# A change to a kernel

A Trainium2 kernel in raw Bass for eight cores. Each change is traced through the code before it is run; then its result is given, and at the end why.

## The inputs

From the reference program:

~~~python
kernel_name = 'mk_adj_preln_d1_adj_r2_b5b278'
_drawn_inputs = setup_inputs
def setup_inputs(seed: int=0):
    np.random.seed(seed)
    _w = jnp.asarray
    def _rec_inputs():
        import jax
        import jax.numpy as jnp
        _gk = jax.random.key(seed)
        x = -0.0001538 + 1 * jax.random.normal(jax.random.fold_in(_gk, 1), (8, 1024, 384), jnp.float32)
        _a = jax.random.bernoulli(jax.random.fold_in(_gk, 2), 0.00195312, (8, 1024, 1024))
        _af = _a.astype(jnp.float32)
        _af = _af * jax.random.uniform(jax.random.fold_in(_gk, 3), (8, 1024, 1024), jnp.float32, 0.05, 0.999992)
        adj = _af
        return (x, adj)
    x, adj = _rec_inputs()
    def _L0_gnn_setup():
        import jax, jax.numpy as jnp
        import numpy as np
        B, N, D, H = (8, 512, 384, 12)
        HD = D // H
        def _split_heads(x):
            b, n, _ = x.shape
            return x.reshape(b, n, H, HD).transpose(0, 2, 1, 3)
        key = jax.random.key(seed)
        ks = jax.random.split(key, 10)
        input_graph = jax.random.normal(ks[0], (B, N, D), dtype=jnp.float32)
        u = jax.random.uniform(ks[1], (B, N, N), dtype=jnp.float32)
        keep = jax.random.uniform(ks[2], (B, N, N)) < 0.15
        adj = jnp.where(keep, u, 0.0)
        s = 1.0 / np.sqrt(D)
        Wq = jax.random.normal(ks[3], (D, D), dtype=jnp.float32) * s
        bq = jnp.zeros((D,), dtype=jnp.float32)
        Wk = jax.random.normal(ks[4], (D, D), dtype=jnp.float32) * s
        bk = jnp.zeros((D,), dtype=jnp.float32)
        Wv = jax.random.normal(ks[5], (D, D), dtype=jnp.float32) * s
        bv = jnp.zeros((D,), dtype=jnp.float32)
        beta = jnp.asarray(0.1, dtype=jnp.float32)
        return {'input_graph': input_graph, 'adj': adj, 'Wq': Wq, 'bq': bq, 'Wk': Wk, 'bk': bk, 'Wv': Wv, 'bv': bv, 'beta': beta}
    _L0_gnn_all = _L0_gnn_setup()
    _L0_gnn_in = {k: v for k, v in _L0_gnn_all.items() if k in ('Wq', 'bq', 'Wk', 'bk', 'Wv', 'bv', 'beta')}
    del _L0_gnn_all
    return {'x': x, 'adj': adj, 'L0_gnn_Wq': _L0_gnn_in['Wq'], 'L0_gnn_bq': _L0_gnn_in['bq'], 'L0_gnn_Wk': _L0_gnn_in['Wk'], 'L0_gnn_bk': _L0_gnn_in['bk'], 'L0_gnn_Wv': _L0_gnn_in['Wv'], 'L0_gnn_bv': _L0_gnn_in['bv'], 'L0_gnn_beta': _L0_gnn_in['beta']}
def setup_inputs(seed=0):
    import zlib
    import numpy as np
    out = dict(_drawn_inputs(seed))
    spreads = {'L0_gnn_bq': (0.0, 0.776), 'L0_gnn_bk': (0.0, 0.8), 'L0_gnn_bv': (0.0, 0.1)}
    factors = {}
    for name, (base, spread) in spreads.items():
        noise = np.random.default_rng([zlib.crc32(name.encode()), seed]).standard_normal(out[name].shape)
        drawn = base * np.exp(spread * noise) if base else spread * noise
        out[name] = jnp.asarray(drawn.astype(out[name].dtype))
    for name, factor in factors.items():
        out[name] = (out[name] * factor).astype(out[name].dtype)
    return out
~~~

## The kernel

This version passes the check below. Parts that the changes do not touch are left out, as marked.

~~~python
import math
from contextlib import ExitStack
import concourse.bass as bass
from concourse import mybir
B, N, D, H = 8, 1024, 384, 12
HD = D // H
P = 128
NT = N // P
KC = D // P
GH = P // HD
NG = H // GH
CW = 512
NHALF = N // CW
TPH = CW // P
EPS = 1e-5
SCALE = 1.0 / math.sqrt(HD)
MASKED = 9.0e15
BIG = 3.0e38
TERMS = ((0, 0), (1, 0), (0, 1))
SK = len(TERMS) * HD
PAIR = 2
PAIRS = NT // PAIR
S_SLOTS = 2
P_SLOTS = 4
T_SLOTS = 2 * GH
UNITS = H * NT
PAIR_UNITS = PAIR * H
GROUP_UNITS = PAIR * GH
GROUPS = UNITS // GROUP_UNITS
BLOCKS = 2 * KC * NHALF
K_BLOCKS = KC * NHALF
LAST_UNITS = UNITS - GROUP_UNITS
ROUND = 4
ROUNDS = UNITS // ROUND
WEIGH_FROM = 3
T_BANKS = 3
K0, K1, Q0, Q1 = range(4)
BLOCK_ORDER = ((K0, 0), (Q0, 0), (K0, 1), (Q0, 1), (K1, 0), (K1, 1), (K0, 2), (K1, 2), (Q0, 2),
               (Q1, 0), (Q1, 1), (Q1, 2))
FIRST_OF_HALF1 = BLOCK_ORDER.index((K1, 0))
TURN_DURING = BLOCK_ORDER.index((Q0, 1))
LOW_LAST = (0, 2, 1)
FIRST_TILES = 2
W_PIECES = ((0, 1), (1, KC))
ADD_FROM = (0, 1, 2, 4, 5, GROUPS - 1)
LATE_V = 2
EARLY_BLOCKS = BLOCKS - KC
STD_TILES = ((0, 2), (2, TPH), (TPH, NT))
WARM_UP = 12
WARM_AFTER = (0, 7)
X_TILES = ((0, 1), (1, 2), (2, 3), (3, TPH), (TPH, 6), (6, NT))
DMA = 16
STACKED = DMA * len(TERMS)
DVE_MASKS = 2
def piece(c):
    return 0 if c == 0 else 1
def unit(u):
    pair, r = divmod(u, PAIR_UNITS)
    h, s = divmod(r, PAIR)
    if u >= LAST_UNITS:
        s, j = divmod(u - LAST_UNITS, GH)
        h = H - GH + j
    return PAIR * pair + s, h, s
def turned_to(u):
    t, h, s = unit(u)
    return (t // PAIR * H + h) % T_SLOTS, s
def visit(q):
    w = q - WEIGH_FROM
    return divmod(w, 2) if 0 <= w < 2 * (GROUPS - 1) else None
def finished(q):
    n, half = divmod(q - WEIGH_FROM, 2)
    return n if half == 1 and 0 <= n < GROUPS - 1 else None
def turned_order():
    order = []
    def turn(u, half):
        if 0 <= u < UNITS:
            order.append((u, half))
# ... lines 78 to 98 left out
        here[b] = turned
    return banks, last
T_BANK, T_BEFORE = turned_order()
def gnn_layer_kernel(nc, x, adj, Wq, bq, Wk, bk, Wv, bv, beta, out):
    fp32, f32r = mybir.dt.float32, mybir.dt.float32r
    ALU, ACT = mybir.AluOpType, mybir.ActivationFunctionType
    x_t = x.rearrange("(t p) d -> p t d", p=P)
    ctx = ExitStack()
    with ctx:
        def sb(name, shape, where=ctx):
            return where.enter_context(nc.sbuf_tensor(name, shape, fp32))
        def bank(name, banks=1):
            return ctx.enter_context(nc.psum_tensor(name, [P, banks, CW], fp32))
        def sem(name):
            return ctx.enter_context(nc.semaphore(name))
        ident = sb("ident", [P, P])
# ... lines 115 to 117 left out
        nbeta = sb("nbeta", [P, 1])
# ... lines 119 to 122 left out
        adj_t = sb("adj_t", [P, N])
        mask = [sb(f"mask{i}", [P, N]) for i in range(2 * PAIR)]
        adj_early = mask[DVE_MASKS:2 * DVE_MASKS]
# ... lines 126 to 130 left out
        x_res = sb("x_res", [P, PAIR, D])
        xb = sb("xb", [P, NT, D])
# ... lines 133 to 137 left out
            wk = sb("wk", [P, 2, KC, D], early)
            k_stage = [sb("k_stage0", [P, 2, N], early)]
            hT0 = sb("hT0", [P, 2, KC, TPH, P], early)
            wv = sb("wv", [P, 2, KC, D], early)
# ... lines 142 to 144 left out
            wq = sb("wq", [P, 2, KC, D], early)
            k_stage += [sb("k_stage2", [P, 2, N], early)]
        q_stage = xb[:].rearrange("p t d -> p (t d)").rearrange("p (c s n) -> p c s n", s=2, c=KC)
        with ExitStack() as units:
            prob = [sb(f"prob{i}", [P, N], units) for i in range(P_SLOTS)]
            pT = [sb(f"pT{i}", [P, NT, PAIR, P], units) for i in range(T_SLOTS)]
        pT = pT[:4] + pT[-1:] + pT[4:-1]
        def stage(s, c, part):
            return k_stage[c][:, part, CW * s:CW * (s + 1)] if s < Q0 else q_stage[:, c, part]
        def h_half(part, i, half):
            return (hT0, hT1)[half][:, part, i]
        def h_tile(part, t):
            return (hT0, hT1)[t // TPH][:, part, :, t % TPH]
        ps_s = bank("ps_s", 2 * S_SLOTS)
        ps_t = [bank(f"ps_t{i}") for i in range(T_BANKS)]
        ps_o = bank("ps_o")
        ps_h = (*ps_t, ps_o)
        ps_v = (ps_o, ps_t[2])
        def kq_bank(m):
            return ps_s[:, m % 4] if m < EARLY_BLOCKS else ps_o[:, 0]
        x_ld = [sem(f"x_ld{i}") for i in range(len(X_TILES))]
        wk_ld, wq_ld = ([sem(f"{n}_ld{i}") for i in range(len(W_PIECES))] for n in ("wk", "wq"))
        wv_ld = sem("wv_ld")
        b_ld, bv_ld, beta_ld = sem("b_ld"), sem("bv_ld"), sem("beta_ld")
        b_mm, b_moved = sem("b_mm"), sem("b_moved")
        c_set = sem("c_set")
        c_neg = sem("c_neg")
        bn_done = sem("bn_done")
        mv_done = sem("mv_done")
        ve_done = sem("ve_done")
        rstd_done = sem("rstd_done")
        xn_done = sem("xn_done")
        ht_mm = sem("ht_mm")
        h_hi, h_lo = sem("h_hi"), sem("h_lo")
        wk_hi, wk_lo, wk_last_lo = sem("wk_hi"), sem("wk_lo"), sem("wk_last_lo")
        wq_hi, wq_lo = sem("wq_hi"), sem("wq_lo")
        wv_hi, wv_lo = sem("wv_hi"), sem("wv_lo")
        kq_mm = sem("kq_mm")
        kq_hi, kq_lo = sem("kq_hi"), sem("kq_lo")
        st_k = [[sem(f"st_k{c}{j}") for j in range(GH)] for c in range(KC)]
        st_q0 = [[sem(f"st_q0{c}{j}") for j in range(GH)] for c in range(KC)]
# ... lines 186 to 188 left out
        adj_early_ld, adj_ld = sem("adj_early_ld"), sem("adj_ld")
        m_set = sem("m_set")
        m_part = sem("m_part")
        m_done = sem("m_done")
# ... lines 193 to 206 left out
        xr_ld = sem("xr_ld")
        out_st = sem("out_st")
        block = ctx.enter_context(nc.Block())
        def stack_q0(queue, c, j):
            for g, (_, b) in enumerate(TERMS):
                queue.dma_start(qs[HD * g:HD * (g + 1), GH * c + j, :],
                                stage(Q0, c, b)[HD * j:HD * (j + 1)]).then_inc(st_q0[c][j], DMA)
        @block.sync
        def _(sp):
            def load_x(i):
                tiles = slice(*X_TILES[i])
                sp.dma_start(xb[:, tiles, :], x_t[:, tiles, :]).then_inc(x_ld[i], DMA)
            def load_w(i, src, ld, n):
                cols = slice(P * W_PIECES[n][0], P * W_PIECES[n][1])
                sp.dma_start(w_raw[i][:, :, cols], src.rearrange("(c p) n -> p c n", p=P)[:, :, cols]).then_inc(ld, DMA)
            for i in range(4):
                load_x(i)
            load_w(0, Wk, wk_ld[0], 0)
            load_w(1, Wq, wq_ld[0], 0)
            for i, src in enumerate((bk, bq)):
                sp.dma_start(b_rows[KC * i:KC * (i + 1), :], src.rearrange("(c p) -> c p", p=P)).then_inc(b_ld, DMA)
            load_x(4)
            load_x(5)
            load_w(0, Wk, wk_ld[1], 1)
            load_w(1, Wq, wq_ld[1], 1)
            sp.dma_start(w_raw[2][:], Wv.rearrange("(c p) n -> p c n", p=P)).then_inc(wv_ld, DMA)
            sp.dma_start(nbeta[:], beta.rearrange("(o n) -> o n", o=1).to_broadcast([P, 1])).then_inc(beta_ld, DMA)
            for t in range(DVE_MASKS):
                sp.dma_start(adj_early[t][:], adj[P * t:P * (t + 1), :]).then_inc(adj_early_ld, DMA)
            sp.dma_start(b_v[:], bv.rearrange("(o n) -> o n", o=1).to_broadcast([P, D])).then_inc(bv_ld, DMA)
            def stack_k(c, j):
                for g, (a, _) in enumerate(TERMS):
                    sp.dma_start(ks[HD * g:HD * (g + 1), GH * c + j, :],
                                 k_stage[c][HD * j:HD * (j + 1), a]).then_inc(st_k[c][j], DMA)
            for c in range(KC):
                sp.wait_ge(kq_lo, BLOCK_ORDER.index((K1, c)) + 1)
                for j in range(GH):
                    stack_k(c, j)
            sp.wait_ge(kq_lo, BLOCK_ORDER.index((Q0, KC - 1)) + 1)
            for j in range(GH):
                stack_q0(sp, KC - 1, j)
            def stack_q1(j):
                for g, (_, b) in enumerate(TERMS):
                    sp.dma_start(qs[HD * g:HD * (g + 1), j::GH, :],
                                 q_stage[HD * j:HD * (j + 1), :, b]).then_inc(st_q1[j], DMA)
            def rows(a, pair):
                return a[PAIR * P * pair:PAIR * P * (pair + 1), :].rearrange("(s p) d -> p s d", p=P)
            for pair in range(PAIRS):
                if pair >= 1:
                    sp.wait_ge(out_st, DMA * pair)
                sp.dma_start(x_res[:], rows(x, pair)).then_inc(xr_ld, DMA)
                if pair == 1:
                    for j in range(GH):
                        sp.wait_ge(qk_done, PAIR_UNITS * pair + PAIR * (H - GH + j + 1))
                        if j == 0:
                            sp.wait_ge(kq_lo, BLOCKS)
                        stack_q1(j)
                if pair == PAIRS - 1:
                    sp.wait_ge(res_done, GROUPS - 1)
                    sp.dma_start(rows(out, pair)[:, :, 0:D - P], x_res[:, :, 0:D - P]).then_inc(out_st, DMA)
                    for s in range(PAIR):
                        sp.wait_ge(last_res_done, s + 1)
                        sp.dma_start(rows(out, pair)[:, s, D - P:D], x_res[:, s, D - P:D]).then_inc(out_st, DMA)
                else:
                    sp.wait_ge(res_done, NG * (pair + 1))
                    sp.dma_start(rows(out, pair), x_res[:]).then_inc(out_st, DMA)
            sp.wait_ge(out_st, DMA * (PAIRS + PAIR))
        @block.gpsimd
        def _(pool):
            nc.gpsimd.memset(ident[:], 0.0).then_inc(c_set, 1)
            nc.gpsimd.memset(expo[:], -0.5).then_inc(c_set, 1)
            pool.wait_ge(c_set, 2)
            nc.gpsimd.affine_select(out=ident[:], in_=ident[:], compare_op=ALU.not_equal, fill=1.0, base=0,
                                    pattern=[[-1, P]], channel_multiplier=1).then_inc(c_set, 1)
            def load_adj(t):
                pool.dma_start(adj_t[:], adj[P * t:P * (t + 1), :]).then_inc(adj_ld, DMA)
            def invert_std(i):
                part = slice(*STD_TILES[i])
                pool.wait_ge(ve_done, i + 1)
                nc.gpsimd.tensor_tensor(rstd[:, part], veps[:, part], expo[:, part], ALU.pow).then_inc(rstd_done, 1)
            invert_std(0)
            invert_std(1)
            invert_std(2)
            pool.wait_ge(wk_hi, len(W_PIECES))
            pool.wait_ge(xn_done, NT)
            cols = slice(P * (KC - 1), P * KC)
            nc.gpsimd.tensor_tensor(wk[:, 1, :, cols].bitcast(f32r), w_raw[0][:, :, cols], wk[:, 0, :, cols],
                                    ALU.subtract).then_inc(wk_last_lo, 1)
            load_adj(DVE_MASKS)
            for c in range(KC - 1):
                pool.wait_ge(kq_lo, BLOCK_ORDER.index((Q0, c)) + 1)
                if c == 0:
                    pool.wait_ge(wk_lo, KC - 1)
                    pool.wait_ge(wk_last_lo, 1)
                    pool.wait_ge(wq_lo, KC)
                else:
                    pool.wait_ge(wv_lo, 1)
                for j in range(GH):
                    stack_q0(pool, c, j)
            def add_x(n):
                pair, g = divmod(n, NG)
                pool.wait_ge(o_done, n + 1)
                pool.wait_ge(xr_ld, DMA * (pair + 1))
                cols = x_res[:, :, P * g:P * (g + 1)]
                nc.gpsimd.tensor_tensor(cols, o_sb[n % 2][:], cols, ALU.add).then_inc(res_done, 1)
            def finish_late():
                pool.wait_ge(bv_ld, DMA)
                for t in range(NT - LATE_V, NT):
                    pool.wait_ge(v_copied, t - (NT - LATE_V) + 1)
                    nc.gpsimd.tensor_tensor(v[:, t, :], v[:, t, :], b_v[:], ALU.add).then_inc(v_biased, 1)
            pool.wait_ge(m_done, DVE_MASKS)
            for t in range(DVE_MASKS, NT):
                m = mask[t % (2 * PAIR)]
                pool.wait_ge(adj_ld, DMA * (t - DVE_MASKS + 1))
                if t >= 2 * PAIR:
                    pool.wait_ge(max_done, PAIR_UNITS * (t // PAIR - 1))
                nc.gpsimd.tensor_scalar(m[:], adj_t[:], 0.0, MASKED, ALU.is_le, ALU.mult).then_inc(m_part, 1)
                nc.gpsimd.tensor_scalar(adj_t[:], adj_t[:], nbeta[:, 0:1], None, ALU.mult).then_inc(m_part, 1)
                pool.wait_ge(m_part, 2 * (t - DVE_MASKS) + 2)
                nc.gpsimd.tensor_tensor(m[:], m[:], adj_t[:], ALU.add).then_inc(m_done, 1)
                if t + 1 < NT:
                    pool.wait_ge(m_done, t + 1)
                    load_adj(t + 1)
                if t == DVE_MASKS:
                    finish_late()
                if t + 1 >= 2 * PAIR:
                    for n in range(ADD_FROM[t + 1 - 2 * PAIR], ADD_FROM[t + 2 - 2 * PAIR]):
                        add_x(n)
        @block.scalar
        def _(act):
            def split_wk(n):
                cols = slice(P * W_PIECES[n][0], P * W_PIECES[n][1])
                act.wait_ge(wk_ld[n], DMA)
                nc.scalar.copy(wk[:, 0, :, cols].bitcast(f32r), w_raw[0][:, :, cols]).then_inc(wk_hi, 1)
            def split_wq(n):
                cols = slice(P * W_PIECES[n][0], P * W_PIECES[n][1])
                act.wait_ge(wq_ld[n], DMA)
                nc.scalar.activation(wq[:, 0, :, cols].bitcast(f32r), w_raw[1][:, :, cols], ACT.Copy,
                                     scale=-SCALE).then_inc(wq_hi, 1)
            def split_h(t):
                act.wait_ge(ht_mm, t + 1)
                nc.scalar.activation(h_tile(0, t).bitcast(f32r),
                                     ps_h[t % 4][:, 0, 0:D].rearrange("p (c n) -> p c n", c=KC),
                                     ACT.Relu).then_inc(h_hi, 1)
            def stage_high(m):
                s, c = BLOCK_ORDER[m]
                act.wait_ge(kq_mm, m + 1)
                if m == 0:
                    act.wait_ge(b_moved, 2)
                if s == Q1:
                    for j in range(GH):
                        act.wait_ge(st_q0[c][j], STACKED)
                nc.scalar.activation(stage(s, c, 0).bitcast(f32r), kq_bank(m), ACT.Identity,
                                     bias=(b_k if s < Q0 else nbq)[:, c:c + 1]).then_inc(kq_hi, 1)
            split_h(0)
            split_h(1)
            split_wk(0)
            split_h(2)
            split_h(3)
            split_wq(0)
            stage_high(0)
            split_wk(1)
            stage_high(1)
            split_wq(1)
            stage_high(2)
            for t in range(TPH, NT):
                split_h(t)
            act.wait_ge(wv_ld, DMA)
            nc.scalar.copy(wv[:, 0].bitcast(f32r), w_raw[2][:]).then_inc(wv_hi, 1)
            for m in range(3, EARLY_BLOCKS):
                stage_high(m)
            def copy_v(t):
                act.wait_ge(v_mm, t + 1)
                nc.scalar.copy(v[:, t, :], ps_v[t % 2][:, 0, 0:D]).then_inc(v_copied, 1)
            def exponentials(u):
                t, h, s = unit(u)
                pair = t // PAIR
                act.wait_ge(max_done, u + 1)
                if u % PAIR_UNITS == 0 and pair >= 2:
                    act.wait_ge(ri_done, NG * (pair - 1))
                p = prob[u % P_SLOTS]
                nc.scalar.activation(p[:], p[:], ACT.Exp, bias=nmax[pair % 2][:, s, h:h + 1], scale=-1.0,
                                     accum_out=rsum[pair % 2][:, s, h:h + 1]).then_inc(exp_done, 1)
            def move_pt(u, half):
                act.wait_ge(t_done[half], u + 1)
                if u >= 2 * GROUP_UNITS:
                    act.wait_ge(pv_done, u // GROUP_UNITS - 1)
                if u in (4, 8):
                    for j in range(GH):
                        act.wait_ge(st_k[u // 4][j], STACKED)
                slot, s = turned_to(u)
                nc.scalar.copy(pT[slot][:, TPH * half:TPH * (half + 1), s],
                               ps_t[T_BANK[u, half]][:, 0].rearrange("p (k n) -> p k n", k=TPH)).then_inc(pt_moved[half], 1)
            def move_o(n):
                act.wait_ge(pv_done, n + 1)
                if n >= 2:
                    act.wait_ge(ot_done, n - 1)
                nc.scalar.copy(oT[n % 2][:], ps_o[:, 0, 0:PAIR * P].rearrange("p (s n) -> p s n", s=PAIR)).then_inc(o_moved, 1)
            def move_last_o(s):
                act.wait_ge(last_pv_done, s + 1)
                if s == 0:
                    act.wait_ge(ot_done, GROUPS - 2)
                nc.scalar.copy(oT[(GROUPS - 1) % 2][:, s], ps_s[:, s, 0:P]).then_inc(last_o_moved, 1)
            def move(u):
                if u >= 0:
                    move_pt(u, 1)
# ... lines 413 to 437 left out
        def _(dve):
            def statistics(t):
                for i, (first, _) in enumerate(X_TILES):
                    if t == first:
                        dve.wait_ge(x_ld[i], DMA)
                nc.vector.bn_stats(stats[:, t, :], xb[:, t, :]).then_inc(bn_done, 1)
            def moments(i):
                tiles, part = range(*STD_TILES[i]), slice(*STD_TILES[i])
                for t in tiles:
                    dve.wait_ge(bn_done, t + 1)
                    nc.vector.bn_aggr(mv[:, t, :], stats[:, t, :]).then_inc(mv_done, 1)
                dve.wait_ge(mv_done, part.stop)
                nc.vector.tensor_scalar(veps[:, part], mv[:, part, 1], EPS, None, ALU.add).then_inc(ve_done, 1)
            def normalise(t):
                for i, (first, _) in enumerate(STD_TILES):
                    if t == first:
                        dve.wait_ge(rstd_done, i + 1)
                nc.vector.tensor_scalar(xb[:, t, :], xb[:, t, :], mv[:, t, 0:1], rstd[:, t:t + 1],
                                        ALU.subtract, ALU.mult).then_inc(xn_done, 1)
            def split_h(t):
                dve.wait_ge(h_hi, t + 1)
                nc.vector.scalar_tensor_tensor(h_tile(1, t).bitcast(f32r),
                                               ps_h[t % 4][:, 0, 0:D].rearrange("p (c n) -> p c n", c=KC), 0.0,
                                               h_tile(0, t), ALU.max, ALU.subtract).then_inc(h_lo, 1)
            def stage_low(m):
                s, c = BLOCK_ORDER[m]
                dve.wait_ge(kq_hi, m + 1)
                nc.vector.scalar_tensor_tensor(stage(s, c, 1).bitcast(f32r), kq_bank(m),
                                               (b_k if s < Q0 else nbq)[:, c:c + 1], stage(s, c, 0),
                                               ALU.add, ALU.subtract).then_inc(kq_lo, 1)
            def split_wk(c):
                cols = slice(P * c, P * (c + 1))
                dve.wait_ge(wk_hi, piece(c) + 1)
                nc.vector.tensor_tensor(wk[:, 1, :, cols].bitcast(f32r), w_raw[0][:, :, cols], wk[:, 0, :, cols],
                                        ALU.subtract).then_inc(wk_lo, 1)
            def split_wq(c):
                cols = slice(P * c, P * (c + 1))
                dve.wait_ge(wq_hi, piece(c) + 1)
                nc.vector.scalar_tensor_tensor(wq[:, 1, :, cols].bitcast(f32r), w_raw[1][:, :, cols], -SCALE,
                                               wq[:, 0, :, cols], ALU.mult, ALU.subtract).then_inc(wq_lo, 1)
            def move_v(t):
                dve.wait_ge(v_mm, t + 1)
                nc.vector.tensor_tensor(v[:, t, :], ps_v[t % 2][:, 0, 0:D], b_v[:], ALU.add).then_inc(v_ev, 1)
            def make_mask(t):
                if t == 0:
                    dve.wait_ge(adj_early_ld, DMA * DVE_MASKS)
                nc.vector.tensor_scalar(mask[t][:], adj_early[t][:], 0.0, MASKED, ALU.is_le, ALU.mult).then_inc(m_set, 1)
                dve.wait_ge(m_set, t + 1)
                nc.vector.scalar_tensor_tensor(mask[t][:], adj_early[t][:], nbeta[:, 0:1], mask[t][:],
                                               ALU.mult, ALU.add).then_inc(m_done, 1)
            for i in range(2):
                for t in range(*STD_TILES[i]):
                    statistics(t)
                moments(i)
                if i == 0:
                    normalise(0)
                    normalise(1)
            split_h(0)
            split_h(1)
            normalise(2)
            normalise(3)
            split_wk(0)
            split_h(2)
            split_h(3)
            dve.wait_ge(b_mm, 1)
            nc.vector.tensor_copy(b_k[:], ps_s[:, 3, 0:KC]).then_inc(b_moved, 1)
            nc.vector.tensor_scalar(nbq[:], ps_s[:, 3, KC:2 * KC], -SCALE, None, ALU.mult).then_inc(b_moved, 1)
            statistics(4)
            statistics(5)
            split_wq(0)
            statistics(6)
            statistics(7)
            moments(2)
            split_wk(1)
            for t in range(TPH, NT):
                normalise(t)
            split_wq(1)
            stage_low(0)
            for t in range(TPH, NT):
                split_h(t)
            stage_low(1)
            stage_low(2)
            stage_low(3)
            split_wq(2)
            stage_low(4)
            dve.wait_ge(wv_hi, 1)
            nc.vector.tensor_tensor(wv[:, 1].bitcast(f32r), w_raw[2][:], wv[:, 0], ALU.subtract).then_inc(wv_lo, 1)
            dve.wait_ge(beta_ld, DMA)
            nc.vector.tensor_scalar(nbeta[:], nbeta[:], -1.0, None, ALU.mult).then_inc(c_neg, 1)
            dve.wait_ge(c_neg, 1)
            for m in range(5, EARLY_BLOCKS):
# ... lines 529 to 534 left out
            def masked_max(u):
                t, h, s = unit(u)
                dve.wait_ge(qk_done, u + 1)
                if u >= P_SLOTS:
                    dve.wait_ge(t_done[1], u - P_SLOTS + 1)
                if h == 0:
                    dve.wait_ge(m_done, t + 1)
                b = 2 * (u % S_SLOTS)
                nc.vector.tensor_tensor_reduce(
                    out=prob[u % P_SLOTS][:], in0=ps_s[:, b:b + 2, :],
                    in1=mask[t % (2 * PAIR)][:].rearrange("p (a n) -> p a n", a=2), scale=1.0, scalar=BIG,
                    op0=ALU.add, op1=ALU.min, accum_out=nmax[t // PAIR % 2][:, s, h:h + 1]).then_inc(max_done, 1)
            def move_pt(u, half):
                dve.wait_ge(t_done[half], u + 1)
                if u >= 2 * GROUP_UNITS:
                    dve.wait_ge(pv_done, u // GROUP_UNITS - 1)
                if u in (4, 8):
                    for j in range(GH):
                        dve.wait_ge(st_k[u // 4][j], STACKED)
                slot, s = turned_to(u)
                nc.vector.tensor_copy(pT[slot][:, TPH * half:TPH * (half + 1), s],
                                      ps_t[T_BANK[u, half]][:, 0].rearrange("p (k n) -> p k n", k=TPH)).then_inc(pt_moved[half], 1)
            def invert_sums(n):
                pair, g = divmod(n, NG)
                dve.wait_ge(exp_done, GROUP_UNITS * (n + 1))
                if n >= 2:
                    dve.wait_ge(o_done, n - 1)
                nc.vector.reciprocal(rinv[n % 2][:], rsum[pair % 2][:, :, GH * g:GH * (g + 1)]).then_inc(ri_done, 1)
            def divide(n):
                dve.wait_ge(ri_done, n + 1)
                dve.wait_ge(ot_done, n + 1)
                if n >= 2:
                    dve.wait_ge(res_done, n - 1)
                nc.vector.tensor_tensor(o_sb[n % 2][:].rearrange("p s (h d) -> p (s h) d", h=GH),
                                        ps_t[T_BANK[n, "o"]][:, 0, 0:PAIR * P].rearrange("p (h d) -> p h d", d=HD),
                                        rinv[n % 2][:].rearrange("p s h -> p (s h)").unsqueeze(2).to_broadcast([P, PAIR * GH, HD]),
                                        ALU.mult).then_inc(o_done, 1)
            def invert_last_sums(s):
                dve.wait_ge(exp_done, LAST_UNITS + GH * (s + 1))
                if s == 0:
                    dve.wait_ge(o_done, GROUPS - 2)
                nc.vector.reciprocal(rinv[(GROUPS - 1) % 2][:, s], rsum[(PAIRS - 1) % 2][:, s, H - GH:H]).then_inc(last_ri_done, 1)
            def divide_last(s):
                dve.wait_ge(last_ri_done, s + 1)
                dve.wait_ge(last_ot_done, s + 1)
                if s == 0:
                    dve.wait_ge(res_done, GROUPS - 2)
                nc.vector.tensor_tensor(o_sb[(GROUPS - 1) % 2][:, s].rearrange("p (h d) -> p h d", h=GH),
                                        ps_s[:, 2 + s, 0:P].rearrange("p (h d) -> p h d", d=HD),
                                        rinv[(GROUPS - 1) % 2][:, s].unsqueeze(2).to_broadcast([P, GH, HD]),
                                        ALU.mult).then_inc(last_o_done, 1)
            def add_last_x(s):
                dve.wait_ge(last_o_done, s + 1)
                if s == 0:
                    dve.wait_ge(xr_ld, DMA * PAIRS)
                cols = x_res[:, s, D - P:D]
                nc.vector.tensor_tensor(cols, o_sb[(GROUPS - 1) % 2][:, s], cols, ALU.add).then_inc(last_res_done, 1)
            def move(u):
                if u >= 0:
                    move_pt(u, 0)
# ... lines 595 to 620 left out
        def _(pe):
            pe.wait_ge(c_set, 3)
            def warm(times):
                for _ in range(times):
                    nc.tensor.matmul(ps_s[:, 1, 0:P], ident[:], ident[:], start=True, stop=True)
            def turn_h(t):
                pe.wait_ge(xn_done, t + 1)
                if t >= 4:
                    pe.wait_ge(h_lo, t - 3)
                for c in range(KC):
                    last = nc.tensor.transpose(ps_h[t % 4][:, 0, P * c:P * (c + 1)],
                                               xb[:, t, P * c:P * (c + 1)], ident[:])
                last.then_inc(ht_mm, 1)
            def order_of_terms(m):
                return LOW_LAST if m < FIRST_OF_HALF1 else tuple(range(len(TERMS)))
            def project_kq(m, n):
                s, c = BLOCK_ORDER[m]
                half, w = s % 2, (wk if s < Q0 else wq)
# ... lines 639 to 645 left out
                    elif m >= 4:
                        pe.wait_ge(kq_lo, m - 3)
                    if m == 3:
                        pe.wait_ge(b_moved, 2)
                if m == FIRST_OF_HALF1:
                    pe.wait_ge(h_lo if b else h_hi, NT)
                if s == K0 and c == KC - 1 and a:
                    pe.wait_ge(wk_last_lo, 1)
                elif s == K0:
                    pe.wait_ge(wk_lo if a else wk_hi, c + 1 if a else piece(c) + 1)
                if s == Q0:
                    pe.wait_ge(wq_lo if a else wq_hi, c + 1 if a else piece(c) + 1)
                for i in range(KC):
                    last = nc.tensor.matmul(kq_bank(m), w[:, a, i, P * c:P * (c + 1)].bitcast(f32r),
                                            h_half(b, i, half).bitcast(f32r),
# ... lines 661 to 663 left out
            def project_first(n, tiles):
                a, b = TERMS[n]
                pe.wait_ge(wk_lo if a else wk_hi, 1)
                pe.wait_ge(h_lo if b else h_hi, tiles.stop)
                for i in range(KC):
                    last = nc.tensor.matmul(ps_s[:, 0, P * tiles.start:P * tiles.stop], wk[:, a, i, 0:P].bitcast(f32r),
                                            hT0[:, b, i, tiles.start:tiles.stop].bitcast(f32r),
                                            start=(n == i == 0), stop=(n == LOW_LAST[-1] and i == KC - 1))
                if n == LOW_LAST[-1] and tiles.stop == TPH:
                    last.then_inc(kq_mm, 1)
            def turn_biases():
                pe.wait_ge(b_ld, 2 * DMA)
                nc.tensor.transpose(ps_s[:, 3, 0:2 * KC], b_rows[:], ident[0:2 * KC, 0:2 * KC]).then_inc(b_mm, 1)
            def project_v(t):
                if t == 0:
                    pe.wait_ge(wv_lo, 1)
                if t >= 2:
                    pe.wait_ge(v_ev, t - 1)
                for n, (a, b) in enumerate(TERMS):
                    for i in range(KC):
                        last = nc.tensor.matmul(ps_v[t % 2][:, 0, 0:D], h_tile(a, t)[:, i].bitcast(f32r),
                                                wv[:, b, i].bitcast(f32r),
                                                start=(n == i == 0), stop=(n == len(TERMS) - 1 and i == KC - 1))
                last.then_inc(v_mm, 1)
# ... lines 688 to 706 left out
            def wait_bank(turned):
                last = T_BEFORE[turned]
                if last is None:
                    if T_BANK[turned] == 2:
                        pe.wait_ge(v_copied, LATE_V)
                elif last[1] == "o":
                    pe.wait_ge(o_done, last[0] + 1)
                else:
                    pe.wait_ge(pt_moved[last[1]], last[0] + 1)
            def turn_probs(u, half):
                if half == 0:
                    pe.wait_ge(exp_done, u + 1)
                wait_bank((u, half))
                for k in range(TPH):
                    cols = slice(CW * half + P * k, CW * half + P * (k + 1))
                    last = nc.tensor.transpose(ps_t[T_BANK[u, half]][:, 0, P * k:P * (k + 1)], prob[u % P_SLOTS][:, cols], ident[:])
                last.then_inc(t_done[half], 1)
# ... lines 724 to 740 left out
            def weigh_last_values(s):
                pe.wait_ge(max_done, UNITS - 1)
                for k in range(NT):
                    if k % TPH == 0:
                        pe.wait_ge(pt_moved[k // TPH], LAST_UNITS + GH * (s + 1))
                    for j in range(GH):
                        h = H - GH + j
                        last = nc.tensor.matmul(ps_s[HD * j:HD * (j + 1), s, 0:P], v[:, k, HD * h:HD * (h + 1)],
                                                pT[turned_to(LAST_UNITS + j)[0]][:, k, s], start=(k == 0), stop=(k == NT - 1))
                last.then_inc(last_pv_done, 1)
            def turn_last_output(s):
                pe.wait_ge(last_o_moved, s + 1)
                pe.wait_ge(max_done, UNITS)
                nc.tensor.transpose(ps_s[:, 2 + s, 0:P], oT[(GROUPS - 1) % 2][:, s], ident[:]).then_inc(last_ot_done, 1)
            def turn_output(n):
                pe.wait_ge(o_moved, n + 1)
                wait_bank((n, "o"))
                for s in range(PAIR):
                    last = nc.tensor.transpose(ps_t[T_BANK[n, "o"]][:, 0, P * s:P * (s + 1)], oT[n % 2][:, s], ident[:])
                last.then_inc(ot_done, 1)
            warm(WARM_UP)
            for t in range(FIRST_TILES):
                turn_h(t)
                warm(WARM_AFTER[t])
            for n in LOW_LAST[:-1]:
                project_first(n, slice(0, FIRST_TILES))
            for t in range(FIRST_TILES, TPH):
                turn_h(t)
            turn_biases()
            project_first(LOW_LAST[-1], slice(0, FIRST_TILES))
            for n in LOW_LAST:
                project_first(n, slice(FIRST_TILES, TPH))
            for m in range(1, EARLY_BLOCKS):
                for i, n in enumerate(order_of_terms(m)):
# ... lines 775 to 784 left out
            def turn(u, half):
                if u >= 0:
                    turn_probs(u, half)
# ... lines 788 to 829 left out
BATCHED = ("x", "adj")
SHARED = ("L0_gnn_Wq", "L0_gnn_bq", "L0_gnn_Wk", "L0_gnn_bk", "L0_gnn_Wv", "L0_gnn_bv", "L0_gnn_beta")
def kernel(**inputs):
# ... lines 833 to 837 left out
    for name in BATCHED + SHARED:
        a = np.ascontiguousarray(inputs[name]).reshape(np.shape(inputs[name]) or (1,))
        for core in range(B):
            maps[core][f"in_{name}"] = a[core] if name in BATCHED else a
        one = maps[0][f"in_{name}"]
        args.append(nc.dram_tensor(f"in_{name}", one.shape, mybir.dt.from_np(one.dtype), kind="ExternalInput").ap())
    args.append(nc.dram_tensor("out", (N, D), mybir.dt.float32, kind="ExternalOutput").ap())
# ... lines 845 to 848 left out
~~~

## The check

Each version is built for the chip and then run in the instruction-level simulator with its race detector on. The run must end, and the outputs must be finite and agree with the reference within bounds. A version can fail by a data race, a semaphore race, a deadlock, NaN or inf, wrong values, a read of memory that it has not written, or a refusal by the build. The simulator fills memory that was never written with NaN and refuses most reads of bytes that still belong to an earlier tile.

## Change 1, to the kernel above

~~~diff
--- before.py
+++ after.py
@@ -47,8 +47,8 @@
 EARLY_BLOCKS = BLOCKS - KC
 STD_TILES = ((0, 2), (2, TPH), (TPH, NT))
 WARM_UP = 12
-WARM_AFTER = (0, 7)
-X_TILES = ((0, 1), (1, 2), (2, 3), (3, TPH), (TPH, 6), (6, NT))
+WARM_AFTER = 2
+X_TILES = ((0, 2), (2, TPH), (TPH, NT))
 DMA = 16
 STACKED = DMA * len(TERMS)
 DVE_MASKS = 2
@@ -102,7 +102,7 @@
 def gnn_layer_kernel(nc, x, adj, Wq, bq, Wk, bk, Wv, bv, beta, out):
     fp32, f32r = mybir.dt.float32, mybir.dt.float32r
     ALU, ACT = mybir.AluOpType, mybir.ActivationFunctionType
-    x_t = x.rearrange("(t p) d -> p t d", p=P)
+    x_t, out_t, adj_t_rows = (a.rearrange("(p t) d -> p t d", t=NT) for a in (x, out, adj))
     ctx = ExitStack()
     with ctx:
         def sb(name, shape, where=ctx):
@@ -151,6 +151,10 @@
         pT = pT[:4] + pT[-1:] + pT[4:-1]
         def stage(s, c, part):
             return k_stage[c][:, part, CW * s:CW * (s + 1)] if s < Q0 else q_stage[:, c, part]
+        def by_key(a):
+            return a[:].rearrange("p (k t) -> p t k", t=NT)
+        def by_tile(a):
+            return a[:].rearrange("p (t k) -> p t k", t=NT)
         def h_half(part, i, half):
             return (hT0, hT1)[half][:, part, i]
         def h_tile(part, t):
@@ -163,8 +167,7 @@
         def kq_bank(m):
             return ps_s[:, m % 4] if m < EARLY_BLOCKS else ps_o[:, 0]
         x_ld = [sem(f"x_ld{i}") for i in range(len(X_TILES))]
-        wk_ld, wq_ld = ([sem(f"{n}_ld{i}") for i in range(len(W_PIECES))] for n in ("wk", "wq"))
-        wv_ld = sem("wv_ld")
+        wk_ld, wq_ld, wv_ld = (sem(f"{n}_ld") for n in ("wk", "wq", "wv"))
         b_ld, bv_ld, beta_ld = sem("b_ld"), sem("bv_ld"), sem("beta_ld")
         b_mm, b_moved = sem("b_mm"), sem("b_moved")
         c_set = sem("c_set")
@@ -176,7 +179,7 @@
         xn_done = sem("xn_done")
         ht_mm = sem("ht_mm")
         h_hi, h_lo = sem("h_hi"), sem("h_lo")
-        wk_hi, wk_lo, wk_last_lo = sem("wk_hi"), sem("wk_lo"), sem("wk_last_lo")
+        wk_hi, wk_lo = sem("wk_hi"), sem("wk_lo")
         wq_hi, wq_lo = sem("wq_hi"), sem("wq_lo")
         wv_hi, wv_lo = sem("wv_hi"), sem("wv_lo")
         kq_mm = sem("kq_mm")
@@ -216,23 +219,19 @@
             def load_x(i):
                 tiles = slice(*X_TILES[i])
                 sp.dma_start(xb[:, tiles, :], x_t[:, tiles, :]).then_inc(x_ld[i], DMA)
-            def load_w(i, src, ld, n):
-                cols = slice(P * W_PIECES[n][0], P * W_PIECES[n][1])
-                sp.dma_start(w_raw[i][:, :, cols], src.rearrange("(c p) n -> p c n", p=P)[:, :, cols]).then_inc(ld, DMA)
-            for i in range(4):
-                load_x(i)
-            load_w(0, Wk, wk_ld[0], 0)
-            load_w(1, Wq, wq_ld[0], 0)
+            def load_w(i, src, ld):
+                sp.dma_start(w_raw[i][:], src.rearrange("(p c) n -> p c n", c=KC)).then_inc(ld, DMA)
+            load_x(0)
+            load_x(1)
+            load_w(0, Wk, wk_ld)
+            load_w(1, Wq, wq_ld)
             for i, src in enumerate((bk, bq)):
                 sp.dma_start(b_rows[KC * i:KC * (i + 1), :], src.rearrange("(c p) -> c p", p=P)).then_inc(b_ld, DMA)
-            load_x(4)
-            load_x(5)
-            load_w(0, Wk, wk_ld[1], 1)
-            load_w(1, Wq, wq_ld[1], 1)
-            sp.dma_start(w_raw[2][:], Wv.rearrange("(c p) n -> p c n", p=P)).then_inc(wv_ld, DMA)
+            load_x(2)
+            load_w(2, Wv, wv_ld)
             sp.dma_start(nbeta[:], beta.rearrange("(o n) -> o n", o=1).to_broadcast([P, 1])).then_inc(beta_ld, DMA)
             for t in range(DVE_MASKS):
-                sp.dma_start(adj_early[t][:], adj[P * t:P * (t + 1), :]).then_inc(adj_early_ld, DMA)
+                sp.dma_start(adj_early[t][:], adj_t_rows[:, t, :]).then_inc(adj_early_ld, DMA)
             sp.dma_start(b_v[:], bv.rearrange("(o n) -> o n", o=1).to_broadcast([P, D])).then_inc(bv_ld, DMA)
             def stack_k(c, j):
                 for g, (a, _) in enumerate(TERMS):
@@ -250,11 +249,11 @@
                     sp.dma_start(qs[HD * g:HD * (g + 1), j::GH, :],
                                  q_stage[HD * j:HD * (j + 1), :, b]).then_inc(st_q1[j], DMA)
             def rows(a, pair):
-                return a[PAIR * P * pair:PAIR * P * (pair + 1), :].rearrange("(s p) d -> p s d", p=P)
+                return a[:, PAIR * pair:PAIR * (pair + 1), :]
             for pair in range(PAIRS):
                 if pair >= 1:
                     sp.wait_ge(out_st, DMA * pair)
-                sp.dma_start(x_res[:], rows(x, pair)).then_inc(xr_ld, DMA)
+                sp.dma_start(x_res[:], rows(x_t, pair)).then_inc(xr_ld, DMA)
                 if pair == 1:
                     for j in range(GH):
                         sp.wait_ge(qk_done, PAIR_UNITS * pair + PAIR * (H - GH + j + 1))
@@ -263,13 +262,13 @@
                         stack_q1(j)
                 if pair == PAIRS - 1:
                     sp.wait_ge(res_done, GROUPS - 1)
-                    sp.dma_start(rows(out, pair)[:, :, 0:D - P], x_res[:, :, 0:D - P]).then_inc(out_st, DMA)
+                    sp.dma_start(rows(out_t, pair)[:, :, 0:D - P], x_res[:, :, 0:D - P]).then_inc(out_st, DMA)
                     for s in range(PAIR):
                         sp.wait_ge(last_res_done, s + 1)
-                        sp.dma_start(rows(out, pair)[:, s, D - P:D], x_res[:, s, D - P:D]).then_inc(out_st, DMA)
+                        sp.dma_start(rows(out_t, pair)[:, s, D - P:D], x_res[:, s, D - P:D]).then_inc(out_st, DMA)
                 else:
                     sp.wait_ge(res_done, NG * (pair + 1))
-                    sp.dma_start(rows(out, pair), x_res[:]).then_inc(out_st, DMA)
+                    sp.dma_start(rows(out_t, pair), x_res[:]).then_inc(out_st, DMA)
             sp.wait_ge(out_st, DMA * (PAIRS + PAIR))
         @block.gpsimd
         def _(pool):
@@ -279,25 +278,25 @@
             nc.gpsimd.affine_select(out=ident[:], in_=ident[:], compare_op=ALU.not_equal, fill=1.0, base=0,
                                     pattern=[[-1, P]], channel_multiplier=1).then_inc(c_set, 1)
             def load_adj(t):
-                pool.dma_start(adj_t[:], adj[P * t:P * (t + 1), :]).then_inc(adj_ld, DMA)
+                pool.dma_start(adj_t[:], adj_t_rows[:, t, :]).then_inc(adj_ld, DMA)
             def invert_std(i):
                 part = slice(*STD_TILES[i])
                 pool.wait_ge(ve_done, i + 1)
                 nc.gpsimd.tensor_tensor(rstd[:, part], veps[:, part], expo[:, part], ALU.pow).then_inc(rstd_done, 1)
             invert_std(0)
             invert_std(1)
+            pool.wait_ge(xn_done, TPH)
+            for c in range(KC):
+                pool.wait_ge(wk_hi, piece(c) + 1)
+                cols = slice(P * c, P * (c + 1))
+                nc.gpsimd.tensor_tensor(wk[:, 1, :, cols].bitcast(f32r), w_raw[0][:, :, cols], wk[:, 0, :, cols],
+                                        ALU.subtract).then_inc(wk_lo, 1)
             invert_std(2)
-            pool.wait_ge(wk_hi, len(W_PIECES))
-            pool.wait_ge(xn_done, NT)
-            cols = slice(P * (KC - 1), P * KC)
-            nc.gpsimd.tensor_tensor(wk[:, 1, :, cols].bitcast(f32r), w_raw[0][:, :, cols], wk[:, 0, :, cols],
-                                    ALU.subtract).then_inc(wk_last_lo, 1)
             load_adj(DVE_MASKS)
             for c in range(KC - 1):
                 pool.wait_ge(kq_lo, BLOCK_ORDER.index((Q0, c)) + 1)
                 if c == 0:
-                    pool.wait_ge(wk_lo, KC - 1)
-                    pool.wait_ge(wk_last_lo, 1)
+                    pool.wait_ge(wk_lo, KC)
                     pool.wait_ge(wq_lo, KC)
                 else:
                     pool.wait_ge(wv_lo, 1)
@@ -320,10 +319,11 @@
                 pool.wait_ge(adj_ld, DMA * (t - DVE_MASKS + 1))
                 if t >= 2 * PAIR:
                     pool.wait_ge(max_done, PAIR_UNITS * (t // PAIR - 1))
-                nc.gpsimd.tensor_scalar(m[:], adj_t[:], 0.0, MASKED, ALU.is_le, ALU.mult).then_inc(m_part, 1)
+                nc.gpsimd.tensor_scalar(by_tile(m), by_key(adj_t), 0.0, MASKED, ALU.is_le, ALU.mult).then_inc(m_part, 1)
+                pool.wait_ge(m_part, 2 * (t - DVE_MASKS) + 1)
                 nc.gpsimd.tensor_scalar(adj_t[:], adj_t[:], nbeta[:, 0:1], None, ALU.mult).then_inc(m_part, 1)
                 pool.wait_ge(m_part, 2 * (t - DVE_MASKS) + 2)
-                nc.gpsimd.tensor_tensor(m[:], m[:], adj_t[:], ALU.add).then_inc(m_done, 1)
+                nc.gpsimd.tensor_tensor(by_tile(m), by_tile(m), by_key(adj_t), ALU.add).then_inc(m_done, 1)
                 if t + 1 < NT:
                     pool.wait_ge(m_done, t + 1)
                     load_adj(t + 1)
@@ -336,11 +336,11 @@
         def _(act):
             def split_wk(n):
                 cols = slice(P * W_PIECES[n][0], P * W_PIECES[n][1])
-                act.wait_ge(wk_ld[n], DMA)
+                act.wait_ge(wk_ld, DMA)
                 nc.scalar.copy(wk[:, 0, :, cols].bitcast(f32r), w_raw[0][:, :, cols]).then_inc(wk_hi, 1)
             def split_wq(n):
                 cols = slice(P * W_PIECES[n][0], P * W_PIECES[n][1])
-                act.wait_ge(wq_ld[n], DMA)
+                act.wait_ge(wq_ld, DMA)
                 nc.scalar.activation(wq[:, 0, :, cols].bitcast(f32r), w_raw[1][:, :, cols], ACT.Copy,
                                      scale=-SCALE).then_inc(wq_hi, 1)
             def split_h(t):
@@ -364,10 +364,10 @@
             split_h(2)
             split_h(3)
             split_wq(0)
+            split_wk(1)
             stage_high(0)
-            split_wk(1)
+            split_wq(1)
             stage_high(1)
-            split_wq(1)
             stage_high(2)
             for t in range(TPH, NT):
                 split_h(t)
@@ -465,11 +465,6 @@
                 nc.vector.scalar_tensor_tensor(stage(s, c, 1).bitcast(f32r), kq_bank(m),
                                                (b_k if s < Q0 else nbq)[:, c:c + 1], stage(s, c, 0),
                                                ALU.add, ALU.subtract).then_inc(kq_lo, 1)
-            def split_wk(c):
-                cols = slice(P * c, P * (c + 1))
-                dve.wait_ge(wk_hi, piece(c) + 1)
-                nc.vector.tensor_tensor(wk[:, 1, :, cols].bitcast(f32r), w_raw[0][:, :, cols], wk[:, 0, :, cols],
-                                        ALU.subtract).then_inc(wk_lo, 1)
             def split_wq(c):
                 cols = slice(P * c, P * (c + 1))
                 dve.wait_ge(wq_hi, piece(c) + 1)
@@ -481,41 +476,32 @@
             def make_mask(t):
                 if t == 0:
                     dve.wait_ge(adj_early_ld, DMA * DVE_MASKS)
-                nc.vector.tensor_scalar(mask[t][:], adj_early[t][:], 0.0, MASKED, ALU.is_le, ALU.mult).then_inc(m_set, 1)
+                nc.vector.tensor_scalar(by_tile(mask[t]), by_key(adj_early[t]), 0.0, MASKED, ALU.is_le, ALU.mult).then_inc(m_set, 1)
                 dve.wait_ge(m_set, t + 1)
-                nc.vector.scalar_tensor_tensor(mask[t][:], adj_early[t][:], nbeta[:, 0:1], mask[t][:],
+                nc.vector.scalar_tensor_tensor(by_tile(mask[t]), by_key(adj_early[t]), nbeta[:, 0:1], by_tile(mask[t]),
                                                ALU.mult, ALU.add).then_inc(m_done, 1)
             for i in range(2):
                 for t in range(*STD_TILES[i]):
                     statistics(t)
                 moments(i)
-                if i == 0:
-                    normalise(0)
-                    normalise(1)
-            split_h(0)
-            split_h(1)
-            normalise(2)
-            normalise(3)
-            split_wk(0)
-            split_h(2)
-            split_h(3)
+            for t in range(TPH):
+                normalise(t)
+            for t in range(TPH):
+                split_h(t)
             dve.wait_ge(b_mm, 1)
             nc.vector.tensor_copy(b_k[:], ps_s[:, 3, 0:KC]).then_inc(b_moved, 1)
             nc.vector.tensor_scalar(nbq[:], ps_s[:, 3, KC:2 * KC], -SCALE, None, ALU.mult).then_inc(b_moved, 1)
-            statistics(4)
-            statistics(5)
             split_wq(0)
-            statistics(6)
-            statistics(7)
+            for t in range(TPH, NT):
+                statistics(t)
             moments(2)
-            split_wk(1)
-            for t in range(TPH, NT):
-                normalise(t)
             split_wq(1)
             stage_low(0)
             for t in range(TPH, NT):
+                normalise(t)
+            stage_low(1)
+            for t in range(TPH, NT):
                 split_h(t)
-            stage_low(1)
             stage_low(2)
             stage_low(3)
             split_wq(2)
@@ -629,7 +615,7 @@
                     pe.wait_ge(h_lo, t - 3)
                 for c in range(KC):
                     last = nc.tensor.transpose(ps_h[t % 4][:, 0, P * c:P * (c + 1)],
-                                               xb[:, t, P * c:P * (c + 1)], ident[:])
+                                               xb[:, t, :].rearrange("p (n c) -> p c n", c=KC)[:, c], ident[:])
                 last.then_inc(ht_mm, 1)
             def order_of_terms(m):
                 return LOW_LAST if m < FIRST_OF_HALF1 else tuple(range(len(TERMS)))
@@ -649,9 +635,7 @@
                         pe.wait_ge(b_moved, 2)
                 if m == FIRST_OF_HALF1:
                     pe.wait_ge(h_lo if b else h_hi, NT)
-                if s == K0 and c == KC - 1 and a:
-                    pe.wait_ge(wk_last_lo, 1)
-                elif s == K0:
+                if s == K0:
                     pe.wait_ge(wk_lo if a else wk_hi, c + 1 if a else piece(c) + 1)
                 if s == Q0:
                     pe.wait_ge(wq_lo if a else wq_hi, c + 1 if a else piece(c) + 1)
@@ -761,11 +745,11 @@
             warm(WARM_UP)
             for t in range(FIRST_TILES):
                 turn_h(t)
-                warm(WARM_AFTER[t])
+            warm(WARM_AFTER)
+            for t in range(FIRST_TILES, TPH):
+                turn_h(t)
             for n in LOW_LAST[:-1]:
                 project_first(n, slice(0, FIRST_TILES))
-            for t in range(FIRST_TILES, TPH):
-                turn_h(t)
             turn_biases()
             project_first(LOW_LAST[-1], slice(0, FIRST_TILES))
             for n in LOW_LAST:
~~~

### Trace

1. The hunks in order.
 - Constants: `WARM_AFTER = 2`; `X_TILES` drops from six pieces to three.
 - Views: `x_t`, `out_t` and `adj_t_rows` are all "(p t) d -> p t d" with t=8. New `by_key` and `by_tile`.
 - Semaphores: `wk_ld` and `wq_ld` become single semaphores; `wk_last_lo` goes.
 - SP: three x loads, whole-weight loads as "(p c) n -> p c n", and adj, x and out rows through the new views.
 - Pool: all three `wk` low parts move here, before `invert_std(2)`. The mask operations use permuted views and gain one `m_part` wait.
 - ACT: both weight splits wait on one semaphore, and `split_wk(1)` and `split_wq(1)` move earlier.
 - DVE: `split_wk` is removed; statistics, normalise and split_h are reordered; `make_mask` uses permuted views.
 - PE: `turn_h` reads xb with column step 3, the K0 waits are unified, and the order of `turn_h` and `project_first` changes.

2. Row permutation. Partition p of tile t now holds row 8p+t. Transposed column 128t+p of K and Q therefore means row 8p+t, and `v[:, t]` has that order too. Is the mask in the same key order? `by_key` reads element 8k+t at index (t, k); `by_tile` writes position 128t+k. Position 128t+k thus gets adj column 8k+t, the key in column 128t+k. For k=127, t=7: column 1023 goes to position 1023. For k=1, t=0: column 8 goes to position 1. Query rows of mask t are `adj_t_rows[:, t, :]`, row 8p+t. The residual `rows(x_t, pair)` and `rows(out_t, pair)` use the same row map, shape [128, 2, 384], like `x_res`. Both the load and the store agree.

3. Feature permutation. `w_raw[i]` partition p, chunk c is now W row 3p+c. `rearrange("p (n c) -> p c n", c=KC)[:, c]` picks column 3n+c as entry n, so hT partition n, chunk c is feature 3n+c. All three weights go through `load_w`, so K, Q and V contract matching features. Biases belong to output columns, whose order is untouched; "(c p) -> c p" stays right. The transpose input is 128 by 128 fp32 in SBUF with partition dim 0 and free step 3, element-aligned. That is a free-dimension step only, legal by the Trainium skill's SBUF page on operand partitions.

4. X loads. `statistics(t)` waits when `t == first`: t=0 on `x_ld0`, t=2 on `x_ld1`, t=4 on `x_ld2`. The loads cover 0:2, 2:4 and 4:8, each with one increment of 16 on its own semaphore. Every tile is covered, and each wait is met only by the full count.

5. Weight load and split. `load_w(0, Wk, wk_ld)` adds 16; `split_wk(0)` and `split_wk(1)` both wait 16, after which all columns have landed. The same holds for wq. `wv_ld` is unchanged. Pool's loop waits `piece(c) + 1`: 1, 2, 2, so each column range of `wk[:, 0]` is written before it is read. `wk_lo` is incremented only by Pool, to 1, 2, 3. PE block (K0, c) waits c+1, so c=2 waits 3, which replaces `wk_last_lo`. Pool's gate before `stack_q0`, formerly `wk_lo` 2 plus `wk_last_lo` 1, is now `wk_lo` 3: the same three reads of `w_raw[0]`. Pool reads and writes only SBUF here, and the f32r subtract was already a Pool form.

6. Does removing DVE's `wk` splits lose an ordering that SP's `stack_k` used? SP waits `kq_lo` 5 for c=0. Block 2 is (K0, 1), and its term with a=1 waits `wk_lo` 2, so `kq_lo` 5 still follows the first two splits. The third split was not before `kq_lo` 5 earlier. The allocation lines of ks and qs are left out; the waits printed retain the old ordering.

7. Deadlock at the start. DVE runs statistics 0..1, moments 0, statistics 2..3, moments 1, normalise 0..3. Pool's `invert_std(0)` and `(1)` need `ve_done` 1 and 2, both from DVE steps that wait on no Pool result. `normalise(0)` waits `rstd_done` 1 and `normalise(2)` waits 2; `xn_done` reaches 4. PE turns 0, 1, warms twice, turns 2, 3 (no `h_lo` wait below t=4). ACT runs `split_h` 0, 1, `split_wk(0)`, `split_h` 2, 3; DVE follows with `split_h` 0..3, so `h_lo` reaches 4. `project_first` needs `wk_hi` 1, `h_hi`, `h_lo`, then `wk_lo` 1. Pool gives `wk_lo` 1 after `xn_done` 4 and `wk_hi` 1. `turn_biases` precedes the first `wk_lo` wait on PE, so DVE's `b_mm` wait is met. `kq_mm` reaches 1.

8. The middle. ACT then does `split_wq(0)`, `split_wk(1)`, `stage_high(0)`, `split_wq(1)`. Pool's `wk_hi` 2 comes from `split_wk(1)`, before ACT waits `kq_mm` 1, so Pool proceeds to `invert_std(2)`. DVE, after the biases, does `split_wq(0)`, statistics 4..7, moments 2 (`ve_done` 3), `split_wq(1)` waiting `wq_hi` 2, which follows `stage_high(0)`; that waits `kq_mm` 1 and `b_moved` 2, both already supplied. Then `stage_low(0)`, normalise 4..7 on `rstd_done` 3, and `stage_low(1)` on `kq_hi` 2. Block 1 is (Q0, 0) and needs `wq_hi` 1 and `wq_lo` 1 only. Does `split_h(4)` on DVE, now behind `stage_low(1)`, close a cycle? ACT's `split_h(4)` follows `stage_high(2)`, hence block 2, which needs `wk_lo` 2. By `TURN_DURING` = 3, tiles 4..7 turn in block 3 (its loop is partly left out), needing `xn_done` 5..8 and `h_lo` 1..4, all supplied by then. Block 3's `wq_lo` 2 came from `split_wq(1)`. No cycle.

9. xb overlay. `q_stage` is xb flattened: block 1 high writes columns 0:512, low 512:1024 (tiles 0 to 2). Those follow `kq_mm` 2, after turns 0..3 on PE, whose MATMULs complete in program order by the Trainium skill's TensorE page. `stage_low(1)` now falls between `normalise(7)` and `split_h(4)`, and touches no tile from 4 up. Block 3 writes columns 1024:2048, tiles 2 to 5. `stage_high(3)` and `stage_low(3)` both follow `split_h(7)` on their engines, which implies `ht_mm` 8 and all turns done. The overlay is safe.

10. PSUM. `warm` still writes `ps_s` bank 1, before block 1 on the same engine. `project_first` on tiles 0:2 finishes all terms before tiles 2:4 start in bank 0, so the second start's cleared bits harm nothing. `turn_h` 2, 3 moved before it write banks `ps_t2` and `ps_o`, first used there. `turn_h(4)` waits `h_lo` 1, after both readers of `ps_t0`.

11. Pool masks. Trip t=2: the first operation gives `m_part` 1, and the wait is 2·0+1. The second rewrites `adj_t` in place, now ordered after a read in a different element order. The wait of 2 precedes the add. Trip t=7: waits 11 and 12; the count before is 10. The add is in place on identical `by_tile` elements. `load_adj(t+1)` still waits `m_done` t+1. In DVE's `make_mask`, source `mask[2+t]` and output `mask[t]` differ, and `m_set` t+1 orders the second pass. All views are 3-D in SBUF with equal shapes.

12. Forecast. Nothing printed breaks. The riskiest access is the strided read of `adj_t` followed by its in-place scaling, closed by `pool.wait_ge(m_part, 2 * (t - DVE_MASKS) + 1)`. What remains open is an unseen line that still names a removed semaphore or relies on an order now shifted. The expected result is a pass.

Verdict before the run: it passes the check (chance of passing: 88 in 100).

### Result

The version passed the check. It also gave the right result on a Trainium2 chip.

## Why change 1 passed

A near version failed with a data race:

~~~text
RaceCondition: Single-core race (core 0)
WRITE(adj_t) without proper synchronization with prior op READ(adj_t) which is Pool instruction #40, but this WRITE is only synchronized with Pool instructions through #14.
Prior Instruction I-206 :  PL TensorScalarPtr wait:S[adj_ld]>=16 out=[dt.float32@mask2_set:[[1024, 128], [1, 1024]]] in=[dt.float32@adj_t_set:[[1024, 128], [1, 8], [8, 128]], 0, 9000000000000000] op0=AluOpType.is_le reverse0=False op1=AluOpType.mult reverse1=False apply_transpose=False is_tensor_scalar_addr=False is_scalar_tensor_tensor=False is_tensor_tensor_scan=False negate_second_output=False  update:S[m_part]++1
[cut]
~~~

From that version to this one:

~~~diff
--- before.py
+++ after.py
@@ -321,4 +321,5 @@
                     pool.wait_ge(max_done, PAIR_UNITS * (t // PAIR - 1))
                 nc.gpsimd.tensor_scalar(by_tile(m), by_key(adj_t), 0.0, MASKED, ALU.is_le, ALU.mult).then_inc(m_part, 1)
+                pool.wait_ge(m_part, 2 * (t - DVE_MASKS) + 1)
                 nc.gpsimd.tensor_scalar(adj_t[:], adj_t[:], nbeta[:, 0:1], None, ALU.mult).then_inc(m_part, 1)
                 pool.wait_ge(m_part, 2 * (t - DVE_MASKS) + 2)
~~~

The place most likely to break was Pool's mask loop. The change makes its first operation read `by_key(adj_t)`, every eighth column at a time, and the next operation rewrites `adj_t[:]` in place in plain order.

The near version lacked only `pool.wait_ge(m_part, 2 * (t - DVE_MASKS) + 1)` between those two. Its message says the WRITE of `adj_t` lacked synchronization with an earlier READ, named as I-206 with input `[[1024, 128], [1, 8], [8, 128]]`, the WRITE being synchronized with Pool only through #14. The printed part does not name the writer, but the scaling that follows is the only later write of `adj_t` left unordered: each `load_adj(t + 1)` waits for `m_done`, which the add gives only after the wait for both `m_part` counts. The later wait for `2 * (t - DVE_MASKS) + 2` comes too late for that write. The added wait is met at t=2 by I-206's own `m_part` increment, and at t=7 by count 11, after 10 from five earlier trips.

The rule, from the message: such a rewrite needs a wait on the reader's completion, since Pool queue order did not count. The starting kernel ran both operations on `adj_t[:]` without that wait and passed; likely the identical pattern let it pass.

The rest holds by matching views: `by_key` and `by_tile` put adj column 8k+t at position 128t+k, and `x_t`, `out_t` and `adj_t_rows` share the row map. This version was right on the chip; no chip run of the near version is shown.

The trace in hindsight. The forecast was right. Step 11 decided it: it recounts `m_part` at t=2 and t=7 (1 and 2, then 11 and 12 after 10) and names the rewrite "ordered after a read in a different element order", which the near version's message confirms. Step 6 leaves the placement of ks and qs to left-out lines, and step 8 takes the turning of tiles 4 to 7 from `TURN_DURING` and a partly left-out loop. Both doubts, and step 12's "an unseen line that still names a removed semaphore", are settled for this run by the pass.

To carry over. When a change gives a Pool read a permuted view of a buffer that the next Pool instruction rewrites in place, check for a wait on the read's own semaphore count between the two, even if the unpermuted pair passed without it.
